# A change to a kernel

A Trainium2 kernel in raw Bass. Each change is traced through the code before it is run; then its result is given, and at the end why.

## The inputs

The reference program's inputs, by name, type and shape:

~~~text
r_x: float32 [1024, 2048]
ids: int32 [1024, 4]
tbl_0: float32 [1000, 4]
tbl_1: float32 [1000, 4]
tbl_2: float32 [10000, 4]
tbl_3: float32 [1000, 4]
W_top1: float32 [2560, 512]
b_top1: float32 [512]
W_top2: float32 [512, 256]
b_top2: float32 [256]
W_top3: float32 [256, 1]
L0_rec_er_W1: float32 [2048, 2048]
L0_rec_er_b1: float32 [2048]
L0_rec_er_g1: float32 [2048]
L0_rec_er_be1: float32 [2048]
L0_rec_er_W2: float32 [2048, 2048]
L0_rec_er_b2: float32 [2048]
L0_rec_ei_W1: float32 [2048, 2048]
L0_rec_ei_b1: float32 [2048]
L0_rec_ei_g1: float32 [2048]
L0_rec_ei_be1: float32 [2048]
L0_rec_ei_W2: float32 [2048, 2048]
L0_rec_ei_b2: float32 [2048]
L0_rec_Wq_r: float32 [512, 512]
L0_rec_bq_r: float32 [512]
L0_rec_Wq_i: float32 [512, 512]
L0_rec_bq_i: float32 [512]
L0_rec_Wk_r: float32 [512, 512]
L0_rec_bk_r: float32 [512]
L0_rec_Wk_i: float32 [512, 512]
L0_rec_bk_i: float32 [512]
L0_rec_Wv_r: float32 [512, 512]
L0_rec_bv_r: float32 [512]
L0_rec_Wv_i: float32 [512, 512]
L0_rec_bv_i: float32 [512]
L0_rec_Wo_r: float32 [512, 512]
L0_rec_bo_r: float32 [512]
L0_rec_Wo_i: float32 [512, 512]
L0_rec_bo_i: float32 [512]
L0_rec_int_Wr: float32 [4, 512, 512]
L0_rec_int_Wi: float32 [4, 512, 512]
L0_rec_meas_Mr: float32 [512, 512]
L0_rec_meas_Mi: float32 [512, 512]
L0_rec_post_W: float32 [512, 512]
L0_rec_post_b: float32 [512]
L0_rec_post_g: float32 [512]
L0_rec_post_be: float32 [512]
~~~

## The kernel

This version passes the check below. Parts that the changes do not touch are left out, as marked.

~~~python
from contextlib import ExitStack
import concourse.bass as bass
from concourse import mybir
ALU = mybir.AluOpType
ACT = mybir.ActivationFunctionType
AX = mybir.AxisListType
F32 = mybir.dt.float32
F32R = mybir.dt.float32r
BF16 = mybir.dt.bfloat16
I32 = mybir.dt.int32
P = 128
BATCH = 1024
IN = 2048
HID = 2048
D = 512
N = 4
H = 8
HD = D // H
TOP1 = 512
TOP2 = 256
NT = BATCH // P
HALF = BATCH // 2
# ... lines 23 to 30 stand in the diff
KT = IN // P
DT = D // P
UNIT = KT * P
QC = UNIT // 4
EPS_LN = 1e-5
EPS_MAG = 1e-8
PHASES = [
    dict(kind="G1", job=0),
    dict(kind="TX", half=0, merge=0),
    dict(kind="G1", job=1, ln=0),
    dict(kind="G2", job=0, merge=1, load_x=1),
    dict(kind="G1", job=2, ln=1),
    dict(kind="G2", job=1, merge=2),
    dict(kind="G1", job=3, ln=2),
    dict(kind="G2", job=2, merge=3, normalize=3),
    dict(kind="TX", half=1, ln=3),
    dict(kind="G2", job=3),
]
_unit = _acc = _store = 0
for _p in PHASES:
    _p["units"] = 4 if _p["kind"] == "TX" else KT
    _p["unit"], _p["acc"], _p["store"] = _unit, _acc, _store
    _unit += _p["units"]
    _p["tiles"] = HT - LATE if _p.get("half") == 0 else HT
    _acc += _p["tiles"] if _p["kind"] == "TX" else KT
    _store += {"G1": 0, "G2": KT, "TX": _p["tiles"] // 2}[_p["kind"]]
UNITS = _unit
STORES = _store
ACCS = _acc
QKV_UNITS = 6
S_PIECES = 4
S_SLOTS = 5
EARLY_QK = 6
RING = 6
SUM_JOBS = [(N, 0), (N, 1)] + [(n, h) for n in range(N) for h in range(2)]
SPLIT_JOBS = [("wo", a, h) for a in range(2) for h in range(2)] + [("wmeas", a, h) for a in range(3) for h in range(2)]
EARLY_JOBS = len(SUM_JOBS)
EARLY_STEP = 2
WARM = 20
TINY = 1.2e-38
CH = 256
PAIRS = [(0, 3, 1), (3, 2, 2), (5, 1, 3)]
PAIR_AT = {}
for _f, _c, _a in PAIRS:
    for _i in range(_c):
        PAIR_AT[(_i, _i + _a)] = _f + _i
BQ_R, BQ_I, BK_R, BK_I, BV_R, BV_I, BO_R, BO_I, POST_G, POST_BE = range(10)
WO, INT, MEAS, POST, TOPZ, TOP2W = 0, 2, 10, 12, 13, 14
def s_piece(dram, t, q):
    return dram["s"][ORDER[t], 1 - q // 2, :, q % 2].rearrange("n p x -> p n x")
def common_buffers(nc, stack, tag):
    def sb(name, shape, dt=F32):
        return stack.enter_context(nc.sbuf_tensor(name + tag, shape, dt))
    return dict(
        cols=sb("cols_sb", [P, 10, DT]),
        neg=sb("neg_bias", [P, DT]),
        ids=sb("ids_sb", [P, NT, N], I32),
        strength=sb("strength", [P, NT, N, N]),
        ident=sb("ident", [P, P]),
        eps2=sb("eps2", [P, 1]),
    )
def attention_buffers(nc, stack):
    def sb(name, shape, dt=F32):
        return stack.enter_context(nc.sbuf_tensor(name, shape, dt))
    return dict(
        s=sb("s_in", [P, S_SLOTS, UNIT]),
        w_qk=sb("w_qk", [P, 2 * DT, UNIT]),
        w_v=sb("w_v", [P, 4, UNIT]),
        v=sb("v_sb", [P, N, 2, D]),
        q_st=sb("q_st", [P, 2, D]),
        k_st=sb("k_st", [P, 2, 2, D]),
# ... lines 102 to 117 left out
    out["ring_r"] = sb("ring_r", [P, RING, UNIT])
# ... lines 119 to 145 left out
def encode(nc, ctx, place, dram, common, att, loaded):
    if True:
        def sb(name, shape, dt=F32):
            return place.enter_context(nc.sbuf_tensor(name, shape, dt))
        def sem(name):
            return ctx.enter_context(nc.semaphore(name))
# ... lines 152 to 154 left out
        with ExitStack() as same:
            early_split = same.enter_context(nc.sbuf_tensor("early_split", [P, 2, 3072], F32))
            early_sum = same.enter_context(nc.sbuf_tensor("early_sum", [P, 2, 3072], F32))
# ... lines 158 to 246 left out
        def qkv_slot(e):
            at = raw[:, 8 * e:8 * e + 6, :].rearrange("p a c -> p (a c)")
            return at[:, 0:UNIT // 2], at[:, UNIT // 2:UNIT], at[:, UNIT:3 * UNIT // 2], at[:, UNIT // 2:3 * UNIT // 2]
        def split_at(k):
            at = early_split[:, k % 2, :]
            return at[:, 0:1024], at[:, 1024:2048], at[:, 2048:3072], at[:, 1024:3072]
        def sum_at(k):
            at = early_sum[:, k % 2, :]
            return at[:, 0:1024], at[:, 1024:2048], at[:, 2048:3072]
# ... lines 256 to 293 left out
        def sync(sp):
            sp.dma_start(w_raw[:, 0, 0:QC], dram["w1r"][0, :, 0:QC]).then_inc(w_piece, 16)
            for q in range(4):
                if q < 2:
                    for c in range(2):
                        at = slice(4 * q + 2 * c, 4 * q + 2 * c + 2)
                        sp.dma_start(raw[:, at, :], dram["x"][0, :, at, :]).then_inc(x0_loaded[2 * q + c], 16)
                        if c == 0:
                            first_quarter(sp, q)
                else:
                    first_quarter(sp, q)
                    at = slice(4 * q, 4 * q + 4)
                    sp.dma_start(raw[:, at, :], dram["x"][0, :, at, :]).then_inc(x0_loaded[q + 2], 16)
            sp.dma_start(vecs[:, :, :], dram["vecs"]).then_inc(vecs_loaded, 16)
            for ph in PHASES:
                name = "wtx" if ph["kind"] == "TX" else ("w1" if ph["kind"] == "G1" else "w2") + "ri"[ph["job"] % 2]
                def load(i, e, first, last, ph=ph, name=name):
# ... lines 311 to 360 left out
                    if ph is PHASES[0] and 2 * i + e >= KT - 2 * LATE:
                        t, z = divmod(2 * i + e - (KT - 2 * LATE), 2)
                        sp.wait_ge(xl_ready, KT)
                        at = HT - LATE + t
                        sp.dma_start(dram["late_x"][t, z].rearrange("p (k c) -> p k c", k=KT),
                                     (x_hi, x_lo)[z][:, :, at * P:(at + 1) * P].bitcast(F32)).then_inc(late_x_stored, 16)
# ... lines 367 to 709 left out
                                        (w_lo[:, q, cols], hi[:, kt, :]))
                            for k, (a_, b_) in enumerate(args):
                                mm = pe.matmul(out, a_, b_, start=(kt == 0 and k == 0), stop=(kt == KT - 1 and k == 2))
                        mm.then_inc(w_used, 1)
                        mean_at, var_at = ((0, 0), (0, 2)) if ln is not None else ((0, 3), (1, 3)) if ph["kind"] == "TX" \
                            else ((0, 2), (1, 2))
                        if merge_of is not None and first and (e, q) == mean_at:
                            pe.wait_ge(lane_mean_ready, merge_of + 1)
                            pe.matmul(mean_bank[:, :], ones[:, :], lane_sum[:, :], start=True, stop=True)\
                              .then_inc(mean_ready, 1)
                        if merge_of is not None and first and (e, q) == var_at:
                            pe.wait_ge(lane_var_ready, merge_of + 1)
                            pe.matmul(sq_bank[:, :], ones[:, :], lane_sq[:, :], start=True, stop=True)\
                              .then_inc(var_ready, 1)
                steps(pe, ph, step)
        return (dict(sync=sync, gpsimd=gpsimd, scalar=scalar, vector=vector, tensor=tensor),
                dict(used=w_used, evacuated=acc_evacuated, stored=stored, early=split_stored + sum_stored))
def blend_units(i):
    inter, tail = i < NT, 2 <= i < NT + 2
    def meas(k):
        return [("meas", k, e) for e in range(2)] if tail else []
    def late(group):
        return [("tx", m, z) for m, z in LATE_UNITS[i - 2][group] if (i - 2, m, z) not in STAY] if i >= NT else []
    out = late(0)
    if inter:
        out += [("o", 0, 0), ("o", 0, 1)]
    out += meas(0) + meas(1)
    if inter:
        out += [("o", 1, 0), ("o", 1, 1)]
    out += meas(2)
    if inter:
        out += [("int", 0, 0), ("int", 1, 0), ("int", 0, 1), ("sum", 0, 0), ("int", 1, 1)]
    out += late(1)
    if i == NT + 1:
        out += [("top2", 0, 1)]
    out += late(2)
    if tail:
        out += [("post", 0, 0)]
    if i == NT + 1:
        out += late(3) + late(4)
    if inter:
        out += [("sum", 1, 0), ("int", 2, 0), ("sum", 2, 0), ("int", 2, 1)]
    if tail:
        out += [("topz", 0, 0)]
    if i == NT:
        out += late(3)
    if inter:
        out += [("int", 3, 0), ("sum", 3, 0), ("int", 3, 1)]
    if tail and i != NT:
        out += [("top2", 0, 0)]
    return out
BLEND = [(i, *u) for i in range(NT + 2) for u in blend_units(i)]
PLACE = {u: k for k, u in enumerate(BLEND)}
def mix(nc, ctx, dram, common, att, blend, loaded, ends):
    if True:
        def sem(name):
            return ctx.enter_context(nc.semaphore("m_" + name))
        cols, neg, ids, strength, ident, eps2 = (common[k] for k in ("cols", "neg", "ids", "strength", "ident", "eps2"))
        w_qk, w_v, v_sb, q_st, k_st = (att[k] for k in ("w_qk", "w_v", "v", "q_st", "k_st"))
        sc, w_att, mx, mask, s_in = (att[k] for k in ("sc", "w_att", "mx", "mask", "s"))
        work, o_sb, stage = (att[k] for k in ("work", "o", "stage"))
        bank = [ctx.enter_context(nc.psum_tensor(f"bank2_{i}", [P, 512], F32)) for i in range(8)]
        names = """consts2 ident_made neg_made gathered
            proj_done proj_free score_done score_free scored mag_ready exp_in exp_ready att_done
            t_done t_copied t_lo dve
            o_half o_done a_ready as_ready int_a rr_ready int_c int_done ri_ready
            squared n2_ready mask_made y_ready ysq_ready norm_ready sup_made sup_transposed sup_t_ready sup_lo_ready sup_re sup_sum sup_sum_t meas_done meas_re meas_parts meas_sq amp_sq_ready amp_ready
            amp_transposed amp_t_ready post_done mean2_ready var2_ready std2_ready z_ready
            z_transposed z_t_ready topz_done h1_ready h1_transposed h1_t_ready top2_done top2_ready y_done
            diag_made xx_made pair_w_made w_free x1_loaded tx_done x1_biased rows_loaded y_stored""".split()
        S = {n: sem(n) for n in names}
# ... lines 781 to 787 stand in the diff
            return bank[f % 3]
        def score_bank(f):
            return bank[3 + f % 4]
        TURN_AFTER = {9: 0, 10: 1, 11: 2, 13: 3, 14: 4, 15: 5, 17: 6, 18: 7}
        def o_part(k):
            return 1 - k // DT, k % DT
        def o_square(k):
            part, ft = o_part(k)
            return o_sb[:, part, :, ft * P:(ft + 1) * P]
        def ring_at(i, kind, a=0, b=0):
            k = PLACE[(i, kind, a, b)]
            return k % RING, 16 * (k // RING + 1)
        def released(i, kind, a, b):
            if kind == "meas":
                return [(S["meas_done"], 3 * (i - 2) + a + 1)]
            if kind == "o":
                return [(S["o_done"], 8 * i + 4 * (a + 1)) if b else (S["o_half"], 2 * i + a + 1)]
# ... lines 805 to 811 stand in the diff
        pb, x_t, pair_zero, sup, ta, small = (blend[k] for k in ("pb", "x_t", "pair_zero", "sup", "ta", "small"))
        y_all, ri_sb, work_b, pa, sup_t = (blend[k] for k in ("y_all", "ri", "work", "pa", "sup_t"))
        tb_low, rr_low, a_late = blend["tb_low"], blend["rr_low"], blend["a_late"]
        tb, x1, rows = (blend[k] for k in ("tb", "x1", "rows"))
        diag_last = a_t[:, 0].rearrange("p k d -> p (k d)").rearrange("p (i j c) -> p i j c", i=N, j=N)
# ... lines 817 to 827 stand in the diff
            return bank[3] if t == NT - 2 else bank[6]
        def topz_bank(t):
            return bank[3] if t == NT - 2 else bank[5]
        def top2_bank(t):
            return bank[2] if t == NT - 2 else bank[4]
        post_b, b_top1, b_top2, w3 = rows[:, 0:512], rows[:, 512:1024], rows[:, 1024:1280], rows[:, 1280:1536]
        def sync(sp):
            def load_s(t, q):
                g = S_PIECES * t + q
                if g >= S_SLOTS:
                    before = g - S_SLOTS
                    sp.wait_ge(S["proj_done"], FILLS * (before // S_PIECES) + (20 if before % S_PIECES < 2 else 24))
                sp.dma_start(s_in[:, g % S_SLOTS, :].rearrange("p (n x) -> p n x", n=N),
                             s_piece(dram, t, q)).then_inc(s_loaded[g % S_SLOTS], 16)
            def load_wo(part, e):
                sp.dma_start(wo[part][e][:, :], dram["wo"][part, e]).then_inc(wo_loaded[part][e], 16)
            def store_o(t, k):
                part, ft = o_part(k)
                sp.wait_ge(S["t_lo"], TURNED * t + k + 1)
                sp.dma_start(dram["o"][t, part, ft // 2, :, :, ft % 2, :], stage[:, k % 2, :, :]).then_inc(o_stored[k % 2], 16)
            def load_stay(at):
                m, z = next(u[1:] for u, place in STAY.items() if place == at)
                sp.dma_start(stay_place(at), dram["wtx_words"][m, z]).then_inc(stay_loaded(at)[0], 16)
            def load_late_x(late):
                for z in range(2):
# ... lines 853 to 870 stand in the diff
                    sp.wait_ge(S["proj_done"], FILLS * (NT - 1) + 16)
                else:
                    for signal, value in released(*BLEND[k - RING]):
                        sp.wait_ge(signal, value)
                slot = k % RING
                if kind == "o":
                    for z in range(2):
                        sp.wait_ge(o_stored[z], 16 * 4 * (i + 1))
                    sp.dma_start(ring_r[:, slot, :], dram["o"][i, a, b].rearrange("p j k c -> p (j k c)"))\
                      .then_inc(ring_loaded[slot], 16)
                elif kind == "meas":
                    sp.dma_start(ring_r[:, slot, :], dram["wmeas"][a, b]).then_inc(ring_loaded[slot], 16)
                elif kind == "tx":
                    sp.dma_start(ring_r[:, slot, :], dram["wtx_words"][a, b]).then_inc(ring_loaded[slot], 16)
                elif kind == "sum":
                    sp.dma_start(ring_f[:, slot, :], dram["wsum"][a]).then_inc(ring_loaded[slot], 16)
                else:
                    unit = {"int": INT + 2 * a + b, "post": POST, "topz": TOPZ, "top2": TOP2W}[kind]
                    size = DT * TOP2 if kind == "top2" else UNIT
                    sp.dma_start(ring_f[:, slot, 0:size], dram["wf"][unit, :, 0:size]).then_inc(ring_loaded[slot], 16)
                if (i, kind, a, b) == (NT - 1, "int", 3, 1):
                    sp.wait_ge(S["o_done"], 8 * NT)
                    load_late_x(0)
                if (kind, a, b) == ("meas", 1, 1) and i < NT:
                    if i > 2:
                        sp.wait_ge(S["h1_ready"], i - 2)
                    sp.dma_start(x1[:, :], dram["t1x"][ORDER[i - 2]]).then_inc(S["x1_loaded"], 16)
            sp.wait_ge(ends["used"], 4 * UNITS)
            for signal in ends["early"]:
                sp.wait_ge(signal, 8 * EARLY_JOBS)
            for h in range(EARLY_QK, 2 * DT):
                sp.dma_start(w_qk[:, h, :], dram["wqkv"][h // 2, h % 2]).then_inc(qk_loaded[h], 16)
            for h in range(4):
                sp.dma_start(w_v[:, h, :], dram["wqkv"][DT + h // 2, h % 2]).then_inc(v_loaded[h // 2], 16)
            for t in range(NT):
                if t == 0:
                    for z in range(2):
                        sp.wait_ge(ends["stored"][z], 16 * STORES)
                if t + 1 < NT:
                    load_s(t + 1, 0)
                if t:
                    for k in range(6):
                        store_o(t - 1, k)
                if t + 1 < NT:
                    load_s(t + 1, 1)
                    load_s(t + 1, 2)
                if t == NT - 1:
                    for k in range(2):
                        load_unit(k)
                    for e in range(2):
                        load_wo(0, e)
                    for k in range(2, 4):
                        load_unit(k)
                if t:
                    store_o(t - 1, 6)
                    store_o(t - 1, 7)
                if t + 1 < NT:
                    load_s(t + 1, 3)
            for k in range(4, RING):
                load_unit(k)
            sp.wait_ge(S["proj_done"], FILLS * NT)
            for e in range(2):
                load_wo(1, e)
            units = iter(range(RING, len(BLEND)))
            for k, then in enumerate((1, 1, 1, 2, 4, 1, 1, 1)):
                for _ in range(then):
                    load_unit(next(units))
                store_o(NT - 1, k)
            for z in range(2):
                sp.wait_ge(o_stored[z], 16 * 4 * NT)
            sp.dma_start(rows[:, :], dram["rows"]).then_inc(S["rows_loaded"], 16)
# ... lines 942 to 1175 left out
        def vector(dve):
# ... lines 1177 to 1265 left out
            dve.wait_ge(S["ident_made"], 1)
            dve.wait_ge(ends["used"], 4 * UNITS)
            a = c.step(dve.tensor_reduce(mask[:, :], ident[:, :].rearrange("p (n b) -> p b n", b=32), AX.X, ALU.add))
            c.wait(a)
            for t in range(NT):
                if t:
                    attend(t - 1, 0)
                extract(t, 0)
                extract(t, 1)
                if t:
                    for k in range(3):
                        turned(t - 1, k)
                extract(t, 2)
                if t:
                    for k in range(3, 6):
                        turned(t - 1, k)
                extract(t, 3)
                softmax(t)
                if t:
                    turned(t - 1, 6)
                    turned(t - 1, 7)
                attend(t, 1)
            attend(NT - 1, 0, (0,))
            def sum_parts(i, mt):
                dve.wait_ge(S["a_ready"], 8 * i + DT + mt + 1)
                dve.tensor_tensor(a_t[:, 2, mt, :], a_t[:, 0, mt, :], a_t[:, 1, mt, :], ALU.add)\
                   .then_inc(S["as_ready"], 1)
            def cross(i, n):
                g = N * i + n
                dve.wait_ge(S["rr_ready"], g + 1)
                dve.wait_ge(S["int_c"], g + 1)
                c.step(dve.tensor_tensor(ri_sb[:, i % 2, 1, n, :], bank[2 * (n % 2) + 1][:, :], rr[:, n % 2, :],
                                         ALU.subtract))
            def parts(i, n):
                re, im, both = ri_sb[:, i % 2, 0, n, :], ri_sb[:, i % 2, 1, n, :], bank[2 * (n % 2)][:, :]
                a = c.k
                dve.wait_ge(S["int_done"], N * i + n + 1)
                c.step(dve.tensor_tensor(re, rr[:, n % 2, :], both, ALU.subtract))
                c.wait(a)
                dve.tensor_tensor(im, im, both, ALU.subtract).then_inc(S["ri_ready"], 1)
            def sup_low(t, part):
                dve.wait_ge(S["sup_t_ready"], 2 * t + part + 1)
                if part == 0:
                    dve.wait_ge(S["sup_re"], t + 1)
                dve.tensor_tensor(rr_low[:, part, :], bank[6 + part][:, :],
                                  sup_t[:, part].bitcast(F32).rearrange("p k c -> p (k c)"), ALU.subtract).then_inc(S["sup_lo_ready"], 1)
            def sup_sum(t):
                dve.wait_ge(S["sup_lo_ready"], 3 * t + 2)
                dve.wait_ge(S["sup_re"], t + 1)
                dve.tensor_tensor(tb[:, :], tb[:, :], bank[7][:, :], ALU.add).then_inc(S["sup_sum"], 1)
            def sup_sum_low(t):
                dve.wait_ge(S["sup_sum_t"], t + 1)
                dve.tensor_tensor(tb_low[:, :], tb[:, :], sup_t[:, 2].bitcast(F32).rearrange("p k c -> p (k c)"),
                                  ALU.subtract).then_inc(S["sup_lo_ready"], 1)
            def tail_parts(t):
                dve.wait_ge(S["meas_re"], t + 1)
                dve.wait_ge(S["meas_done"], 3 * t + 3)
                if t == NT - 1:
                    dve.tensor_tensor(tb[:, :], ta[:, :], bank[5][:, :], ALU.subtract).then_inc(S["meas_parts"], 1)
                    dve.wait_ge(S["meas_parts"], t + 1)
                else:
                    a = c.step(dve.tensor_tensor(tb[:, :], ta[:, :], bank[5][:, :], ALU.subtract))
                    c.wait(a)
                a = c.step(dve.tensor_tensor(ta[:, :], bank[6][:, :], ta[:, :], ALU.subtract))
                c.wait(a)
                dve.tensor_tensor(ta[:, :], ta[:, :], bank[5][:, :], ALU.subtract).then_inc(S["meas_parts"], 1)
            def tail_amp_sq(t):
                dve.wait_ge(S["meas_sq"], 2 * t + 2)
                dve.tensor_tensor(ta[:, :], ta[:, :], tb[:, :], ALU.add).then_inc(S["amp_sq_ready"], 1)
            def tail_x1(t):
                late = t - (NT - LATE)
# ... lines 1337 to 1343 stand in the diff
                dve.tensor_tensor(x1[:, :], x1[:, :] if late < 0 else bank[late][:, :], b_top1, ALU.add)\
                   .then_inc(S["x1_biased"], 1)
            def tail_mean(t):
                dve.wait_ge(S["post_done"], t + 1)
                a = c.step(dve.scalar_tensor_tensor(ta[:, :], bank[4][:, :], 1.0, post_b, ALU.mult, ALU.add,
                                                    accum_out=small[:, 7:8]))
                c.wait(a)
                dve.tensor_scalar(small[:, 2:3], small[:, 7:8], -1.0 / D, None,
                                  ALU.mult).then_inc(S["mean2_ready"], 1)
            def tail_z(t):
                dve.wait_ge(S["std2_ready"], t + 1)
                a = c.step(dve.reciprocal(small[:, 1:2], small[:, 0:1]))
                c.wait(a)
                dve.tensor_scalar(tb[:, :], ta[:, :], small[:, 2:3], small[:, 1:2], ALU.add, ALU.mult)\
                   .then_inc(S["z_ready"], 1)
            def tail_h1(t):
                dve.wait_ge(S["topz_done"], t + 1)
                dve.wait_ge(S["x1_biased"], t + 1)
                h1 = x1 if t == NT - 2 else tb
                a = c.step(dve.tensor_tensor(h1[:, :], topz_bank(t)[:, :], x1[:, :], ALU.add))
                c.wait(a)
                dve.tensor_scalar(h1[:, :], h1[:, :], 0.0, None, ALU.max).then_inc(S["h1_ready"], 1)
            def tail_y(t):
                late = t >= NT - 2
                src, at = (top2_bank(t), pb) if late else (ta, ta)
                dve.wait_ge(S["top2_done" if late else "top2_ready"], t + 1)
                if late:
                    c.wait(c.k)
                a = c.step(dve.tensor_tensor(at[:, 0:TOP2], src[:, 0:TOP2], b_top2, ALU.add))
                c.wait(a)
                dve.scalar_tensor_tensor(at[:, TOP2:2 * TOP2], at[:, 0:TOP2], 0.0, w3, ALU.max, ALU.mult,
                                         accum_out=y_all[:, t:t + 1]).then_inc(S["y_done"], 1)
            t0, t1 = work_b[:, 0:2048], work_b[:, 2048:4096]
            newton = [0]
            def squares_sum(t):
                if t == 0:
                    dve.wait_ge(S["gathered"], 16 * NT * N)
                if t == NT - 1:
                    dve.wait_ge(S["squared"], N * t + 2)
                    c.step(dve.scalar_tensor_tensor(t0[:, 0:2 * D], t0[:, 0:2 * D], TINY, t1[:, 0:2 * D], ALU.max, ALU.add))
                    dve.wait_ge(S["squared"], N * t + N)
                    dve.scalar_tensor_tensor(t0[:, 2 * D:4 * D], t0[:, 2 * D:4 * D], TINY, t1[:, 2 * D:4 * D], ALU.max,
                                             ALU.add).then_inc(S["n2_ready"], 1)
                    return
                dve.wait_ge(S["squared"], N * t + N)
                dve.scalar_tensor_tensor(t0, t0, TINY, t1, ALU.max, ALU.add).then_inc(S["n2_ready"], 1)
            def zeros(t):
                dve.wait_ge(S["n2_ready"], t + 1)
                c.wait(c.k)
                dve.tensor_scalar(zero[:, :, :].rearrange("p n d -> p (n d)"), t0, TINY, None,
                                  ALU.is_equal).then_inc(S["mask_made"], 1)
                dve.wait_ge(S["mask_made"], t + 1)
                for f, k, apart in PAIRS:
                    c.step(dve.tensor_tensor(pair_zero[:, f:f + k, :], zero[:, 0:k, :], zero[:, apart:apart + k, :],
                                             ALU.add))
            def phases(t, k):
                ri = [ri_sb[:, t % 2, part, :, :].rearrange("p n d -> p (n d)") for part in range(2)]
                if k == 0:
                    dve.wait_ge(S["ysq_ready"], t + 1)
                    dve.wait_ge(S["mask_made"], t + 1)
                    newton[0] = c.step(dve.tensor_tensor(pa[:, :], pa[:, :], t0, ALU.mult))
                if k == 1:
                    c.wait(newton[0])
                    newton[0] = c.step(dve.scalar_tensor_tensor(t1, pa[:, :], 3.0, t1, ALU.subtract, ALU.mult))
                if k == 2:
                    c.wait(newton[0])
                    c.step(dve.scalar_tensor_tensor(t0, ri[0], -0.5, t1, ALU.mult, ALU.mult))
                    c.step(dve.scalar_tensor_tensor(pa[:, :], ri[1], -0.5, t1, ALU.mult, ALU.mult))
            cos, sin = t0.rearrange("p (n d) -> p n d", n=N), pa[:, :].rearrange("p (n d) -> p n d", n=N)
            xx = t1[:, 0:6 * CH].rearrange("p (j d) -> p j d", j=6)
# ... lines 1414 to 1437 left out
            def superpose_last(e):
# ... lines 1439 to 1444 left out
                for pair in range(2):
                    js = slice(2 * pair, 2 * pair + 2)
                    for part in range(2):
                        ins = dve.tensor_tensor(out[:, part, js, :], ri_sb[:, (NT - 1) % 2, part, js, cs],
                                                bank[w_banks[e][pair]][:, :].rearrange("p (j d) -> p j d", j=2), ALU.mult)
# ... lines 1450 to 1605 left out
        def tensor(pe):
# ... lines 1607 to 1697 left out
            def project_out(i, part, e):
                o = unit(i, "o", part, e, True).rearrange("p (j k c) -> p j k c", j=2, k=2).bitcast(F32R)
                if i == 0:
                    pe.wait_ge(wo_loaded[part][e], 16)
# ... lines 1702 to 1734 left out
                w = tiles(unit(i, "sum", n))
                product_of(bank[2 * (n % 2) + 1][:, :], lambda kt: a_t[:, 2, kt, n * P:(n + 1) * P],
                           lambda kt: w[:, kt, :], "int_c")
            def product_imag(i, n):
                w = tiles(unit(i, "int", n, 1))
                if n == 0:
                    pe.wait_ge(S["a_ready"], 8 * i + 8)
                pe.wait_ge(S["rr_ready"], N * i + n + 1)
                product_of(bank[2 * (n % 2)][:, :], lambda kt: a_t[:, 1, kt, n * P:(n + 1) * P],
                           lambda kt: w[:, kt, :], "int_done")
            def sup_transpose(t):
                pe.wait_ge(S["sup_made"], 2 * t + 2)
                if t == 0:
                    pe.wait_ge(S["t_copied"], TURNED * NT)
                else:
                    if t < NT - 1:
                        pe.wait_ge(S["h1_t_ready"], t)
                    pe.wait_ge(S["amp_t_ready"], t)
                    pe.wait_ge(S["z_t_ready"], DT * t)
                transposes(bank[6], sup[:, 0, :], None)
                transposes(bank[7], sup[:, 1, :], "sup_transposed")
            def measure(t, k):
                if k == 0 and t == NT - 1:
                    pe.wait_ge(S["mean2_ready"], t)
                elif k == 0 and t:
                    pe.wait_ge(S["top2_ready"], t)
                if k == 1 and t and t < NT - 1:
                    pe.wait_ge(S["h1_ready"], t)
                pe.wait_ge(S["sup_lo_ready"], 3 * t + k + 1)
                low = rr_low[:, k, :] if k < 2 else tb_low[:, :]
                x = [sup_t[:, k], low.rearrange("p (k c) -> p k c", k=DT)]
                for e in range(2):
                    w = unit(t + 2, "meas", k, e, True).rearrange("p (j k c) -> p j k c", j=2, k=2).bitcast(F32R)
                    for half in range(2):
                        for j, (a_, b_) in enumerate(THREE):
                            mm = pe.matmul(bank[4 + k][:, :], x[a_][:, 2 * e + half, :], w[:, b_, half, :],
                                           start=e + half + j == 0, stop=e + half == 2 and j == 2)
                mm.then_inc(S["meas_done"], 1)
            def weigh_last(e, pairs):
                x = xx_last[e].rearrange("p (j d) -> p j d", j=6)
                pe.wait_ge(S["xx_made"], e + 1)
                if (e, pairs[0]) == (1, 1):
                    pe.wait_ge(S["w_free"], 1)
                for pair in pairs:
                    for j in (2 * pair, 2 * pair + 1):
                        out = bank[w_banks[e][pair]][:, j % 2 * CH:(j % 2 + 1) * CH]
                        own = j % 2 or (e, pair) == (1, 1)
                        others = [i for i in range(N) if i != j]
                        if own:
                            pe.matmul(out, diag_last[:, j, j, :], ones_last, start=True, stop=False)
                        for i in others:
                            mm = pe.matmul(out, diag_last[:, i, j, :], x[:, PAIR_AT[(min(i, j), max(i, j))], :],
                                           start=False, stop=i == others[-1])
                    mm.then_inc(S["pair_w_made"], 1)
            def weigh_own(e, pair):
                pe.wait_ge(S["diag_made"], 1 + N * N)
                pe.wait_ge(S["ri_ready"], N * NT)
                pe.matmul(bank[w_banks[e][pair]][:, 0:CH], diag_last[:, 2 * pair, 2 * pair, :], ones_last,
                          start=True, stop=False)
            def late_x(t, group):
                late = t - (NT - LATE)
                x = [wo[late][e][:, :].rearrange("p (k c) -> p k c", k=KT).bitcast(F32R) for e in range(2)]
                for m, z in LATE_UNITS[t][group]:
                    at = LATE_AT[(t, m, z)]
                    if (t, m, z) in STAY:
                        place = STAY[(t, m, z)]
                        pe.wait_ge(*stay_loaded(place))
                        w = stay_place(place)
                    else:
                        w = unit(t + 2, "tx", m, z, True)
                    w = w.rearrange("p (k c) -> p k c", k=4).bitcast(F32R)
# ... lines 1806 to 1812 stand in the diff
                            mm = pe.matmul(bank[late][:, :], x[e][:, 4 * m + kt, :], w[:, kt, :],
                                           start=at + kt + e == 0, stop=(at, kt, e) == (7, 3, 1 - z))
                    mm.then_inc(S["tx_done"], 1)
            def amp_transpose(t):
                pe.wait_ge(S["amp_ready"], t + 1)
                transposes(bank[6], tb, "amp_transposed")
            def post(t):
                pe.wait_ge(S["amp_t_ready"], t + 1)
                w = tiles(unit(t + 2, "post"))
                product_of(bank[4][:, :], lambda kt: x_t[:, kt, :], lambda kt: w[:, kt, :], "post_done")
            def z_transpose(t):
                pe.wait_ge(S["z_ready"], t + 1)
                transposes(bank[7], tb, "z_transposed")
            def top1(t):
                w = tiles(unit(t + 2, "topz"))
                if t == NT - 2:
                    pe.wait_ge(S["sup_made"], 2 * (NT - 1) + 1)
                for kt in range(DT):
                    pe.wait_ge(S["z_t_ready"], DT * t + kt + 1)
                    mm = pe.matmul(topz_bank(t)[:, :], x_t[:, kt, :], w[:, kt, :], start=kt == 0, stop=kt == DT - 1)
                mm.then_inc(S["topz_done"], 1)
            def h1_transpose(t):
                pe.wait_ge(S["h1_ready"], t + 1)
                transposes(h1_bank(t), x1 if t == NT - 2 else tb, "h1_transposed")
            def top2(t):
                pe.wait_ge(S["h1_t_ready"], t + 1)
                w = unit(NT + 1, "top2", 0, 1) if t == NT - 2 else unit(t + 2, "top2")
                w = w[:, 0:DT * TOP2].rearrange("p (k c) -> p k c", k=DT)
                product_of(top2_bank(t)[:, 0:TOP2], lambda kt: x_t[:, kt, :], lambda kt: w[:, kt, :], "top2_done")
            for i in range(NT + 2):
                inter, tail = i < NT, i >= 2
                if inter:
                    project_out(i, 0, 0)
                    project_out(i, 0, 1)
                if i == 0:
# ... lines 1848 to 1855 stand in the diff
                if i == NT + 1:
                    h1_transpose(NT - 2)
                if inter:
                    project_out(i, 1, 0)
                if i == 0:
                    turn(NT - 1, 1)
                if inter:
                    project_out(i, 1, 1)
                if i == 0:
                    turn(NT - 1, 2)
                if tail:
                    measure(i - 2, 2)
                if inter:
                    product_real(i, 0)
                if i == 0:
                    turn(NT - 1, 3)
                if inter:
# ... lines 1873 to 1878 stand in the diff
                    top2(NT - 2)
                if tail:
                    amp_transpose(i - 2)
                if inter:
                    product_imag(i, 1)
                if i == 0:
                    turn(NT - 1, 4)
                if i >= NT:
                    late_x(i - 2, 2)
                if i == NT:
                    weigh_own(0, 0)
                    weigh_own(0, 1)
                    weigh_own(1, 0)
                if tail:
                    post(i - 2)
                if i == NT:
                    weigh_last(0, (0, 1))
                if i == NT + 1:
                    late_x(i - 2, 3)
                if i == NT:
                    z_transpose(i - 2)
                    weigh_last(1, (0,))
                    weigh_last(1, (1,))
                if inter:
                    product_sums(i, 1)
                if i == 0:
                    turn(NT - 1, 5)
                if inter:
                    product_real(i, 2)
                if i == 0:
                    turn(NT - 1, 6)
                if inter:
                    product_sums(i, 2)
                if tail and i != NT:
                    z_transpose(i - 2)
                if i == 0:
                    turn(NT - 1, 7)
                if inter:
                    product_imag(i, 2)
                if i == NT + 1:
                    late_x(i - 2, 4)
                if tail:
                    top1(i - 2)
                if i == NT:
                    late_x(i - 2, 3)
                if inter:
                    product_real(i, 3)
                    product_sums(i, 3)
                if tail and i != NT:
                    h1_transpose(i - 2)
                if inter:
                    product_imag(i, 3)
                if tail and i != NT:
                    top2(i - 2)
                if 1 <= i <= NT:
                    sup_transpose(i - 1)
        return dict(sync=sync, gpsimd=gpsimd, scalar=scalar, vector=vector, tensor=tensor)
def kernel(**inputs):
    import numpy as np
    import concourse.bacc as bacc
    from concourse.bass_utils import run_bass_kernel_spmd
    a = {k: np.asarray(v) for k, v in inputs.items()}
    def rec(name):
        return a["L0_rec_" + name]
    def stationary_units(w):
        o, n = w.shape
        return np.ascontiguousarray(w.reshape(o // P, P, n // P, P).transpose(0, 3, 2, 1)).reshape(o // P, P, n)
    def moving_unit(w):
        n, o = w.shape
        u = np.ascontiguousarray(w.reshape(n // P, P, o).transpose(1, 0, 2)).reshape(P, n // P * o)
# ... lines 1949 to 1982 left out
    dram = {k: nc.dram_tensor(k, v.shape, mybir.dt.from_np(v.dtype), kind="ExternalInput").ap()
            for k, v in arrays.items()}
    dram["s"] = nc.dram_tensor("s", (NT, 2, N, 2, P, 2 * 2 * P), F32, kind="Internal").ap()
    dram["wqkv"] = nc.dram_tensor("wqkv", (QKV_UNITS, 2, P, UNIT), F32, kind="Internal").ap()
    dram["wo"] = nc.dram_tensor("wo", (2, 2, P, UNIT), F32, kind="Internal").ap()
    dram["wmeas"] = nc.dram_tensor("wmeas", (3, 2, P, UNIT), F32, kind="Internal").ap()
    dram["wsum"] = nc.dram_tensor("wsum", (N + 1, P, UNIT), F32, kind="Internal").ap()
    dram["o"] = nc.dram_tensor("o", (NT, 2, 2, P, 2, DT // 2, D), F32, kind="Internal").ap()
    dram["late_x"] = nc.dram_tensor("late_x", (LATE, 2, P, KT * P), F32, kind="Internal").ap()
    dram["wtx_words"] = nc.dram_tensor("wtx_words", (4, 2, P, UNIT), F32, kind="Internal").ap()
    dram["t1x"] = nc.dram_tensor("t1x", (NT, P, TOP1), F32, kind="Internal").ap()
    dram["out"] = nc.dram_tensor("out", (P, NT), F32, kind="ExternalOutput").ap()
# ... lines 1995 to 2030 left out
~~~

## The check

Each version is built for the chip and then run in the instruction-level simulator with its race detector on. The run must end, and the outputs must be finite and agree with the reference within bounds. A version can fail by a data race, a semaphore race, a deadlock, NaN or inf, wrong values, a read of memory that it has not written, or a refusal by the build. The simulator fills memory that was never written with NaN and refuses most reads of bytes that still belong to an earlier tile. The race detector takes semaphore waits and drains, with what follows from them, as order. Queue order serves between TensorE's matmuls and transposes, except in the row-tile case below; on another engine it does not order a compute instruction's write after an earlier compute instruction's read, whatever the distance. It also counts as data races, when nothing orders them, two engines on one PSUM bank and 32-partition quadrant, reads included; two matmuls from different row tiles of one tiling mode into one bank and quadrant; and two Pool instructions in which different Q7 cores both read or both write the same 16 partitions, the cores being counted from each operand's start partition. A wait on an engine's compute instruction covers its earlier compute instructions. Most reads of SBUF or PSUM bytes last written under another tensor's name are refused, padding included.

## Change 1, to the kernel above

~~~diff
--- before.py
+++ after.py
@@ -23,8 +23,8 @@
 HT = HALF // P
 ORDER = (0, 1, 4, 5, 6, 7, 2, 3)
 LATE = 2
-LATE_UNITS = {NT - 2: ((), ((0, 0), (0, 1), (1, 0), (1, 1), (2, 0), (2, 1)), (), ((3, 1),), ((3, 0),)),
-              NT - 1: (((1, 0),), ((2, 0), (1, 1)), ((0, 1),), ((3, 0), (0, 0)), ((2, 1), (3, 1)))}
+LATE_UNITS = {NT - 2: (((1, 0), (2, 0)), ((0, 0), (0, 1), (1, 1), (2, 1)), (), ((3, 1),), ((3, 0),)),
+              NT - 1: (((1, 0), (2, 0)), ((1, 1), (2, 1)), ((0, 1),), ((3, 0), (0, 0)), ((3, 1),))}
 STAY = {(NT - 2, 1, 0): 1, (NT - 2, 2, 0): 2, (NT - 2, 3, 0): 0,
         (NT - 1, 1, 0): 1, (NT - 1, 2, 0): 2, (NT - 1, 3, 0): 0, (NT - 1, 1, 1): 3, (NT - 1, 2, 1): 4}
 LATE_AT = {(t, *u): k for t, groups in LATE_UNITS.items() for k, u in enumerate(sum(groups, ()))}
@@ -781,7 +781,7 @@
         wo_loaded = [[sem(f"wo_loaded{part}{e}") for e in range(2)] for part in range(2)]
         o_stored = [sem(f"o_stored{k}") for k in range(2)]
         ring_loaded = [sem(f"ring_loaded{k}") for k in range(RING)]
-        late_w_loaded = [sem(f"late_w_loaded{k}") for k in range(3)]
+        late_w_loaded = [sem(f"late_w_loaded{k}") for k in range(2)]
         s_loaded, qk_loaded, v_loaded = loaded["s"], loaded["w_qk"], [sem(f"v_loaded{k}") for k in range(2)]
         FILLS, SCORES, TURNED = 24, 16, 8
         def fill_bank(f):
@@ -805,7 +805,7 @@
             if kind in ("int", "sum"):
                 return [(S["int_c" if kind == "sum" else ("int_a", "int_done")[b]], N * i + a + 1)]
             if kind == "tx":
-                return [(S["tx_done"], 8 * (i - NT) + LATE_AT[(i - 2, a, b)] + 1)]
+                return [(S["tx_done"], late_count(i - 2, LATE_AT[(i - 2, a, b)]))]
             return [(S[{"post": "post_done", "topz": "topz_done", "top2": "top2_done"}[kind]], i - 1 - b)]
         ring_f, ring_r, a_t, rr, zero = (blend[k] for k in ("ring_f", "ring_r", "a_t", "rr", "zero"))
         wo = blend["wo"]
@@ -817,11 +817,13 @@
         ri_free = ri_sb[:, NT % 2].rearrange("p r n d -> p (r n d)")
         xx_last = [work_b[:, 2048:2048 + 6 * CH], ri_free[:, 0:6 * CH]]
         ones_last, prod_last = ri_free[:, 6 * CH:7 * CH], ri_free[:, 8 * CH:16 * CH]
-        w_banks = [(2, 3), (1, 2)]
+        w_banks = [(2, 3), (5, 2)]
+        def late_count(t, at):
+            return at + 1 + (0 if at < 2 else 2) if t == NT - 2 else at + 1 + (2 if at < 2 else 8)
         def stay_place(at):
             return a_late[:, at, :] if at < 3 else wo[0][at - 3][:, :]
         def stay_loaded(at):
-            return (late_w_loaded[at], 16) if at < 3 else (wo_loaded[0][at - 3], 48)
+            return (wo_loaded[0][at - 3], 48) if at > 2 else (late_w_loaded[1], 32) if at else (late_w_loaded[0], 16)
         def out_bank(i, part, mt):
             return bank[4 + mt] if (i, part) == (1, 0) else bank[mt]
         def h1_bank(t):
@@ -853,18 +855,16 @@
                     sp.dma_start(wo[late][z][:, :], dram["late_x"][late, z]).then_inc(wo_loaded[late][z], 16)
             def load_unit(k):
                 i, kind, a, b = BLEND[k]
-                if (i, kind, a, b) == (NT, "tx", 1, 1):
+                if (i, kind, a, b) == (NT, "tx", 0, 0):
                     sp.wait_ge(S["int_done"], N * NT)
                     load_stay(1)
-                if (i, kind, a, b) == (NT, "tx", 2, 1):
                     load_stay(2)
-                if (i, kind, a, b) == (NT + 1, "meas", 1, 0):
                     load_late_x(1)
                 if (i, kind, a, b) == (NT + 1, "meas", 2, 0):
                     sp.wait_ge(S["pair_w_made"], 4)
                     load_stay(0)
                 if (i, kind, a, b) == (NT + 1, "top2", 0, 1):
-                    sp.wait_ge(S["tx_done"], 8)
+                    sp.wait_ge(S["tx_done"], late_count(NT - 2, 7))
                     load_stay(3)
                     load_stay(4)
                 if k < RING:
@@ -1337,7 +1337,7 @@
                 if late < 0:
                     dve.wait_ge(S["x1_loaded"], 16 * t + 16)
                 else:
-                    dve.wait_ge(S["tx_done"], 8 * late + 8)
+                    dve.wait_ge(S["tx_done"], late_count(t, 7))
                     dve.wait_ge(S["h1_ready"], t)
                 if t == 0:
                     dve.wait_ge(S["rows_loaded"], 16)
@@ -1806,7 +1806,6 @@
                     if at == 0:
                         for half in range(2):
                             pe.wait_ge(wo_loaded[late][half], 32)
-                    if at == 0 and late == 0:
                         pe.wait_ge(S["ri_ready"], N * NT - 1)
                     for kt in range(4):
                         for e in range(2 - z):
@@ -1848,8 +1847,6 @@
                     turn(NT - 1, 0)
                 if i == NT + 1:
                     late_x(NT - 2, 4)
-                if i >= NT:
-                    late_x(i - 2, 0)
                 if tail:
                     measure(i - 2, 0)
                     measure(i - 2, 1)
@@ -1873,6 +1870,9 @@
                     product_real(i, 1)
                     product_imag(i, 0)
                     product_sums(i, 0)
+                if i == NT:
+                    late_x(NT - 2, 0)
+                    late_x(NT - 1, 0)
                 if i >= NT:
                     late_x(i - 2, 1)
                 if i == NT + 1:
~~~

### Trace

1. The hunks in order.
 - LATE_UNITS: for t=6, units (1,0),(2,0) move to group 0. For t=7, group 0 is (1,0),(2,0), group 1 is (1,1),(2,1), and group 4 is (3,1).
 - late_w_loaded: three semaphores become two.
 - `released` for "tx": takes its value from `late_count`.
 - w_banks[1][0]: bank 1 becomes bank 5. `late_count` is added, and `stay_loaded` puts places 1 and 2 on late_w_loaded[1] at 32.
 - load_unit: stays 1 and 2 and `load_late_x(1)` (wo[1]) are issued at (8,tx,0,0). The wait before stays 3 and 4 uses `late_count`.
 - tail_x1: its tx_done wait is renumbered.
 - late_x: the ri_ready wait now applies to both tiles.
 - PE: group 0 of both tiles runs at i=8 before group 1, and the old group 0 call is removed.

2. LATE_AT by hand. For t=6: (1,0)=0, (2,0)=1, (0,0)=2, (0,1)=3, (1,1)=4, (2,1)=5, (3,1)=6, (3,0)=7. For t=7: (1,0)=0, (2,0)=1, (1,1)=2, (2,1)=3, (0,1)=4, (3,0)=5, (0,0)=6, (3,1)=7. Each tile holds eight distinct units, so no product is lost or repeated.

3. Is the ring order still the PE order? `late` drops units in STAY. At i=8, group 0 is all stay, group 1 gives (0,0),(0,1),(1,1),(2,1), and group 3 gives (3,1). At i=9, groups 0 and 1 are all stay, group 2 gives (0,1), group 3 gives (0,0), and group 4 gives (3,1). The old tables give the same lists, since (2,1) of t=7 was a stay in group 4. BLEND is unchanged, and the PE takes those units in that order.

4. tx_done. PE order is 6/at0, 6/at1 (1,2); 7/at0, 7/at1 (3,4); 6/at2..5 (5..8); 6/at6 (9) from `late_x(i - 2, 3)` at i=8; 6/at7 (10) from `late_x(NT - 2, 4)` at i=9; then 7/at2..7 (11..16).
 `late_count(6,0)`=1, (6,2)=5, (6,4)=7, (6,7)=10; `late_count(7,0)`=3, (7,2)=11, (7,7)=16. All agree. The Trainium skill's TensorE page has matmuls complete in program order, so a count names its unit.

5. Start and stop in bank[late]. The first matmul of at 0 has `at + kt + e == 0`. For t=6 the last unit (3,0) has z=0 and ends at e=1=1-z. For t=7, (3,1) has z=1 and only e=0, again 1-z. Each group has one start. Bank 1 is now open from i=8 until tx_done 16, so another write there would destroy it.

6. Who else touches bank 1 in that window? weigh_own(1,0) did, and `w_banks = [(2, 3), (5, 2)]` moves it. The remaining printed PE targets at i=8 and 9 are banks 4, 5, 6 (measure), 4 (post), 6 and 7 (transposes), 3 or 5 (topz), 3 or 6 (h1), 2 or 4 (top2), 0 (late tile 0). None is bank 1.
 Is bank 1 free at its start? Its last product is product_sums(7,2), read by cross(7,2). parts(7,2) takes `a = c.k`, waits on it, and increments ri_ready to 31. The PE waits for `N * NT - 1` = 31 at at==0 of both tiles. That also covers parts(7,2) reading bank 0.

7. Is bank 5 free when weigh_own(1,0) writes it? measure(6,1) filled it, and tail_parts(6) reads it twice before meas_parts 7. meas_sq follows, then amp_sq_ready, then amp_ready. The PE runs `pe.wait_ge(S["amp_ready"], t + 1)` in amp_transpose(6) before weigh_own. The scalar links between these signals stand in left-out lines, but each consumes the value the former made. The reads are ordered before the write.

8. Does anything enter bank 5 before superpose_last(1) has read it? At i=8, post writes 4, z_transpose 7, top1(6) bank 3, sup_transpose(7) 6 and 7. The next writer is measure(7,1), which waits sup_lo_ready 23. That comes after sup_transpose(7), with sup_made >= 16, made from those products. `topz_bank(7)` comes later still. Within the bank, weigh_own starts columns 0:256, weigh_last(1,(0,)) finishes them with start=False, then j=1 starts the other half. The clear of the first half's bits falls after its last accumulate. The pairing with bank 2 and its w_free wait are unchanged.

9. Can wo[1] be overwritten at (8,tx,0,0)? `sp.wait_ge(S["int_done"], N * NT)` = 32 is product_imag(7,3), after project_out(7,1,0/1) on the PE, the last printed readers. wo_loaded[1][e] goes 16 then 32, and late_x(7,0) waits 32 for both halves. The second increment follows the first PE wait through int_done. dram["late_x"] for tile 1 was stored in the same early loop as tile 0, which is loaded earlier; the wait on late_x_stored stands in left-out lines.

10. Stays 1 and 2. a_late is created in left-out lines. Stay 1's write comes at the same int_done 32 bound as before, and stay 2 always followed it on SP. Only their place among the loads moves. If they lie over a_t[:, 1] and a_t[:, 2], product_sums(7,3) and product_imag(7,3) are the last readers and 32 covers both. Diagonals live in a_t[:, 0], and place 0 still waits for pair_w_made 4.

11. Can late_w_loaded[1] be met too early? The DMA page warns that two DMAs in flight on one semaphore can fill an intermediate count. The increments total exactly 16+16=32 and the only wait value is 32, so it needs both in full. load_stay runs once per place. Place 0 uses [0] at 16. Places 3 and 4 keep 48 on wo_loaded[0].

12. Places 3 and 4 overwrite wo[0], which is x of tile 6. The wait is `late_count(NT - 2, 7)` = 10, the final tile-6 unit. late_x(7,1) reads them as weights with x from wo[1], and waits 48. This closes.

13. Deadlock? SP at (8,tx,0,0) waits int_done 32; every ring unit through (7,int,3,1) is loaded before. Its slot release is meas_done for (8,meas,0,0), and measure(6,0) comes before late_x(6,0) on the PE. late_x(6,0) and (7,0) then need stays 1 and 2 and wo[1], all issued ahead of that slot wait.
 (9,meas,2,0) needs pair_w_made 4 and topz_done 7, both from i=8. (9,meas,2,1) needs tx_done 9, the 6/at6 unit, also at i=8. (9,top2,0,1) needs 10: late_x(6,4) opens i=9 and needs only stay 0, already issued. late_x(7,1) needs places 3 and 4, issued just after that wait. No cycle.

14. tail_x1(6) waits 10, the same matmul the old 8 named, and reads bank 0. tail_x1(7) waits 16, the last unit, and reads bank 1. Their places in the DVE stream are unchanged, so its order gains no new dependence.

15. Forecast. No printed fault remains. The riskiest new accesses are the long-open group in bank 1, closed by w_banks moving to bank 5 and the ri_ready wait of 31, and the write of bank 5, closed by the amp_ready wait in amp_transpose(6). The remaining doubt is left-out code touching bank 1, bank 5 or wo[1] in the widened window. The version is expected to pass.

Verdict before the run: it passes the check (chance of passing: 86 in 100).

### Result

The version passed the check.

## Why change 1 passed

A near version failed with a data race:

~~~text
RaceCondition: Single-core race (core 0)
WRITE(ring_r) without proper synchronization with prior op WRITE(ring_r) that updates m_ring_loaded2 to 512, but this WRITE only waited on m_ring_loaded2 >= 496. Both are SDMA packets (numbered per (queue, engine) ring, over the whole run, in the order their producers registered them): prior is packets on HWDGE queue of SP (qSPDynamicHW) engines 0,1,2,3,4,5,6,7,8,9,10,11,12,13,14,15 (#590 on engine 0); current is packets on HWDGE queue of SP (qSPDynamicHW) engines 0,1,2,3,4,5,6,7,8,9,10,11,12,13,14,15 (#596 on engine 0): same ring (engine 0), but no packet from #590 up to (not including) #596  [cut]
[cut]
~~~

From that version to this one:

~~~diff
--- before.py
+++ after.py
@@ -806,5 +806,5 @@
                 return [(S["int_c" if kind == "sum" else ("int_a", "int_done")[b]], N * i + a + 1)]
             if kind == "tx":
-                return [(S["tx_done"], 8 * (i - NT) + LATE_AT[(i - 2, a, b)] + 1)]
+                return [(S["tx_done"], late_count(i - 2, LATE_AT[(i - 2, a, b)]))]
             return [(S[{"post": "post_done", "topz": "topz_done", "top2": "top2_done"}[kind]], i - 1 - b)]
         ring_f, ring_r, a_t, rr, zero = (blend[k] for k in ("ring_f", "ring_r", "a_t", "rr", "zero"))
@@ -819,4 +819,6 @@
         ones_last, prod_last = ri_free[:, 6 * CH:7 * CH], ri_free[:, 8 * CH:16 * CH]
         w_banks = [(2, 3), (5, 2)]
+        def late_count(t, at):
+            return at + 1 + (0 if at < 2 else 2) if t == NT - 2 else at + 1 + (2 if at < 2 else 8)
         def stay_place(at):
             return a_late[:, at, :] if at < 3 else wo[0][at - 3][:, :]
@@ -863,5 +865,5 @@
                     load_stay(0)
                 if (i, kind, a, b) == (NT + 1, "top2", 0, 1):
-                    sp.wait_ge(S["tx_done"], 8)
+                    sp.wait_ge(S["tx_done"], late_count(NT - 2, 7))
                     load_stay(3)
                     load_stay(4)
@@ -1336,5 +1338,5 @@
                     dve.wait_ge(S["x1_loaded"], 16 * t + 16)
                 else:
-                    dve.wait_ge(S["tx_done"], 8 * late + 8)
+                    dve.wait_ge(S["tx_done"], late_count(t, 7))
                     dve.wait_ge(S["h1_ready"], t)
                 if t == 0:
~~~

The easiest place to break was the ring release. The new PE order puts `late_x(NT - 1, 0)` between groups 0 and 1 of tile 6, so `tx_done` reaches 3 and 4 on tile 7's units.

Unit (8,tx,0,0) is BLEND entry 188: slot 2, ring_loaded2 = 512, at = 2. Its matmuls bring `tx_done` to 5. Entry 194, (8,tx,3,1), refills the slot. The near version's `8 * (i - NT) + LATE_AT[...] + 1` waited for 3, which tile 7's first unit meets before the PE takes unit 188. The PE had then waited only for ring_loaded2 at 496, entry 182's fill for `measure(6, 0)`. The message says exactly this: prior WRITE to 512, only 496 waited on.

`late_count(i - 2, LATE_AT[...])` gives 5, which covers the PE's wait for 512 and its reads. The same function turns the wait before `load_stay(3)` from 8 into 10, and those of `tail_x1` from 8 and 16 into 10 and 16. An 8 is met before at 6 and 7 of tile 6, which still read `wo[0]` and add into bank 0. With the mended release of entry 194, SP has already waited for 9 before `load_stay(3)`, so there an 8 would leave only at 7 uncovered. The wait in `tail_x1` would by itself cover neither unit (not run alone).

The rule comes from the code's counts, the message and the TensorE page's program-order completion. On a chip the early refill could replace weights not yet read (not run).

The trace in hindsight. The forecast was right. Step 4 decided it: it recounted `tx_done` as 1,2 / 3,4 / 5..8 / 9 / 10 / 11..16 and matched `late_count` to it. Steps 12 and 13 applied the same count to the stays and the slot releases. Steps 7, 9 and 10 leaned partly on left-out code: the scalar chain to `amp_ready`, the wait on `late_x_stored`, and where `a_late` lies. The pass settles these for the simulator's check, along with the doubt in step 15 about unseen users of bank 1, bank 5 and `wo[1]`.

To carry over. When matmul groups that increment one shared semaphore are interleaved in a new order, recount every wait on it, ring-slot releases included, and check that each value is reached only by the unit it is meant to name.
